# A change to a kernel

A Trainium2 kernel in raw Bass. Each change is traced through the code before it is run; then its result is given, and at the end why.

## The inputs

From the reference program:

~~~python
kernel_name = 'mk_flamingo_gated_d2_seqx_r4_3807a4'
~~~

The reference program's inputs, by name, type and shape:

~~~text
x: float32 [16, 256, 256]
ctx_1024: float32 [16, 256, 256]
g_xattn: float32 [2]
g_ffn: float32 [2]
L0_xattn_Wq: float32 [256, 256]
L0_xattn_bq: float32 [256]
L0_xattn_Wk: float32 [256, 256]
L0_xattn_bk: float32 [256]
L0_xattn_Wv: float32 [256, 256]
L0_xattn_bv: float32 [256]
L0_xattn_Wo: float32 [256, 256]
L0_xattn_bo: float32 [256]
L0_ffn_gate_w: float32 [8, 256]
L0_ffn_w1: float32 [8, 256, 896]
L0_ffn_w2: float32 [8, 896, 256]
L0_ffn_w3: float32 [8, 256, 896]
L1_xattn_Wq: float32 [256, 256]
L1_xattn_bq: float32 [256]
L1_xattn_Wk: float32 [256, 256]
L1_xattn_bk: float32 [256]
L1_xattn_Wv: float32 [256, 256]
L1_xattn_bv: float32 [256]
L1_xattn_Wo: float32 [256, 256]
L1_xattn_bo: float32 [256]
L1_ffn_router_weight: float32 [16, 256]
L1_ffn_e_bias: float32 [16]
L1_ffn_gate_w: float32 [16, 128, 256]
L1_ffn_up_w: float32 [16, 128, 256]
L1_ffn_down_w: float32 [16, 256, 128]
L1_ffn_sh_gate_w: float32 [256, 256]
L1_ffn_sh_up_w: float32 [256, 256]
L1_ffn_sh_down_w: float32 [256, 256]
~~~

## The kernel

This version passes the check below. Parts that the changes do not touch are left out, as marked.

~~~python
import math
from contextlib import ExitStack
import numpy as np
import concourse.bass as bass
from concourse import mybir
F32 = mybir.dt.float32
I32 = mybir.dt.int32
F16 = mybir.dt.float16
U32 = mybir.dt.uint32
ACT = mybir.ActivationFunctionType
ALU = mybir.AluOpType
AX = mybir.AxisListType
P = 128
D = 256
KT = D // P
B, S = 16, 256
TT = S // P
# ... lines 18 to 21 left out
H, DH = 16, 16
SLOT = 32
GH = P // SLOT
G = H // GH
# ... lines 26 to 40 left out
def flamingo_kernel(nc, a, out):
    def sb(name, shape, dt):
        return nc.alloc_sbuf_tensor(name, shape, dt)
# ... lines 44 to 54 left out
    ident16 = sb("ident16", [P, P], F16)
# ... lines 56 to 59 left out
    psum = nc.alloc_psum_tensor("ps", [P, 8, 512], F32)
# ... lines 61 to 72 left out
    masks = lb("max_masks", [P, 3 * P], F16)
# ... lines 74 to 81 left out
    PER = dict(xn=1, tx=1, tc=1, kp=1, qp=1, vp=1, sc=8, mx=8, av=4, ot=2, ont=1, y=1,
               xh=1, ch=1, kh=1, qh=1, vv=1, ex=8, take=2, oh=1,
               xl=1, cl=1, kl=1, ql=1, max=8, rd=2, on=2, ol=1, xnew=1, st=2, agg=2,
               krot=1, qrot=1, kf=1, qf=1, qdup=1, mask=8, neg=2)
    rope_only = ("krot", "qrot", "kf", "qf", "neg")
    asem = {k: sem("a_" + k) for k in PER}
# ... lines 88 to 148 left out
    def scale_ops(eng, c, k):
        var, r, h = mv[:, c, 1], rstd[:, c], nwt[:, c]
        if k == 0:
            return eng.tensor_scalar(var, var, EPS, None, ALU.add)
        if k == 1:
            return eng.tensor_scalar(r.bitcast(I32), var.bitcast(I32), -0.5, float(0x5f3759df), ALU.mult, ALU.add)
# ... lines 155 to 160 left out
        return eng.scalar_tensor_tensor(r, h, 1.5, r, ALU.add, ALU.mult)
# ... lines 162 to 174 left out
    def scale_step(dve, L, group, k):
# ... lines 176 to 180 left out
        scale_ops(nc.vector, slice(first * TT, end * TT), k).then_inc(in_scaled, 1)
    def pair_first(dve, L, p, k):
        if L or p or k:
            dve.wait_ge(scaled, PAIR_STEPS * (B // 2 * L + p) + k)
        if k == 0:
            dve.wait_ge(asem["agg"], 2 * B * L + 4 * (p + 1))
        scale_ops(nc.vector, slice(2 * p * TT, 2 * (p + 1) * TT), k).then_inc(scaled, 1)
    def pair_newton(pool, L, p, k):
        pool.wait_ge(scaled, PAIR_STEPS * (B // 2 * L + p) + k)
        c = slice(2 * p * TT, 2 * (p + 1) * TT)
# ... lines 191 to 199 left out
        elif k % 4 == 0:
            ins = pool.tensor_scalar(h, h, -0.5, 1.5, ALU.mult, ALU.add)
# ... lines 202 to 251 left out
        half = RT // TT * E0
# ... lines 253 to 260 left out
    def route_choose(dve, n, bank, part):
        V = nc.vector
        if part == 0:
            logits = psum[:, bank, 0:RT * E0].rearrange("p (t e) -> p t e", e=E0)
            dve.wait_ge(lg_done, n + 1)
            link(dve, V.tensor_reduce(r_mx[:, :], logits, AX.X, ALU.max))
            V.tensor_tensor(r_lg[:, :, :], logits, r_mx[:, :].unsqueeze(2).broadcast_to([P, RT, E0]),
                            ALU.subtract).then_inc(sh_ready, 1)
        if part == 1:
            dve.wait_ge(ex_ready, n + 1)
            link(dve, V.tensor_reduce(r_rs[:, :], r_pr[:, :, :], AX.X, ALU.add))
# ... lines 272 to 283 left out
        if part == 4:
# ... lines 285 to 288 left out
            V.tensor_tensor(r_msk[:, :, :], r_oh[:, 0, :, :], r_oh[:, 1, :, :], ALU.add).then_inc(m_ready, 1)
            for k in range(2):
                V.tensor_tensor(r_tmp[:, 1, k, :, :], r_oh[:, k, :, :], r_pr[:, :, :], ALU.mult)
    def route_place(dve, n, bank, part):
        V = nc.vector
        here = slice(n * RT, (n + 1) * RT)
        if part == 0:
# ... lines 296 to 303 left out
            link(dve, V.tensor_reduce(r_pk[:, :, :, :].rearrange("p a k t -> p (a k t)"),
                                      r_tmp[:, :, :, :, :].rearrange("p a k t e -> p (a k t) e"), AX.X, ALU.add))
        if part == 1:
            V.tensor_scalar(r_keep[:, :, :], r_pk[:, 0, :, :], float(CAP), None, ALU.is_le)
            link(dve, V.scalar_tensor_tensor(r_row[:, :, :], r_tf[:, :, :].rearrange("p t k -> p k t"), float(ROWS0),
                                             r_pk[:, 0, :, :], ALU.mult, ALU.add))
            link(dve, V.tensor_tensor(r_row[:, :, :], r_row[:, :, :],
                                      r_base[:, here].unsqueeze(1).broadcast_to([P, 2, RT]), ALU.add))
            link(dve, V.tensor_scalar(r_far[:, :, :], r_keep[:, :, :], -float(1 << 20), float(1 << 20),
                                      ALU.mult, ALU.add))
            V.tensor_tensor(r_sidx[:, :, here], r_row[:, :, :], r_far[:, :, :], ALU.add).then_inc(idx_ready, 1)
# ... lines 315 to 330 left out
    def set_buffers(pool, L, v, kT2, qT2, half):
        pool.memset(v[:, :, :, :, DH:SLOT], 1.0)
        pool.memset(kT2[:, :, :, DH:SLOT], 0.0)
        last = pool.memset(qT2[:, :, :, :, DH:SLOT], 0.0)
# ... lines 335 to 338 left out
        last = pool.memset(kT2[:, :, :, DH:DH + 1], 1.0)
        if L:
            last.then_inc(buffers_set, 1)
        if L == 0:
# ... lines 343 to 345 left out
            for u in range(3):
                pool.memset(qT2[:, u, 0, :, DH + 1:DH + 2], soft)
                pool.memset(qT2[:, u, 0, :, DH + 2:DH + 3], exact - soft)
            nc.gpsimd.affine_select(half[:, :], half[:, :], [[1, P]], ALU.is_ge, 0.5, base=0, channel_multiplier=-1)
    def setup(v, kT2, qT2, half, later):
# ... lines 351 to 365 left out
        def heads16(L, i):
            return raw[L][:, i, :, :].rearrange("p k (h r) -> p k h r", r=SLOT)[:, :, :, 0:DH]
        def split(L, i):
            t = layer_weights[L][i][:, :, :, :]
            return t.rearrange("p s k (h d) -> p s k h d", h=H) if i < 2 else t
        def bias_rows(L, i):
            return psum[:, 4 * L + 2 + i, :].rearrange("p (h r) -> p h r", r=SLOT)[:, :, 0:DH]
        with nc.Block() as block:
            @block.sync
            def _(sp):
                sp.dma_start(graw[:, :], a["gates"]).then_inc(consts_loaded, 16)
                sp.dma_start(ident32[:, :], a["ident"]).then_inc(consts_loaded, 16)
                for L in range(2):
                    counter = weights_in[L]
                    for i, k in enumerate(("bk", "bq")):
                        sp.dma_start(bcols[L][:, i, :], a[f"L{L}_{k}"]).then_inc(counter, 16)
                    for p0 in (0, SLOT):
                        sp.dma_start(brows[L][p0:p0 + 1, :], a[f"L{L}_bo"]).then_inc(counter, 16)
                    sp.dma_start(bvcs[L][:, :], a[f"L{L}_bv"]).then_inc(counter, 16)
                    for i, k in enumerate(("wk", "wq", "wv", "wo")):
# ... lines 386 to 389 left out
                sp.dma_start(masks[:, 0:2 * P], a["L1_masks"][:, 2:4, :].rearrange("p a n -> p (a n)"))\
                  .then_inc(weights_in[1], 16)
                sp.dma_start(masks[:, 2 * P:3 * P], a["L1_masks"][:, 2, :]).then_inc(weights_in[1], 16)
# ... lines 393 to 403 left out
            def _(pool):
# ... lines 405 to 411 left out
                for L in range(2):
# ... lines 413 to 416 left out
                    if L == 0:
                        set_buffers(pool, 0, v, kT2, qT2, half)
# ... lines 419 to 440 left out
            def _(act):
# ... lines 442 to 444 left out
                A(ident16[:, :], ident32[:, :], ACT.Copy)
                for L in range(2):
# ... lines 447 to 462 left out
                    for i, t in enumerate((bk, bq)):
# ... lines 464 to 467 left out
                    A(bhis[L][SLOT:SLOT + 1, 2, :], brows[L][SLOT:SLOT + 1, :], ACT.Copy).then_inc(b_hi, 1)
                act.wait_ge(r_T, 1)
                for i, t in enumerate((cos, sin)):
# ... lines 471 to 473 left out
            def _(dve):
                V = nc.vector
                dve.wait_ge(gate_set, 1)
                for L in range(2):
# ... lines 478 to 489 left out
                    for p0 in (0, SLOT):
                        row = brows[L][p0:p0 + 1, :]
                        last = V.scalar_tensor_tensor(row, row, gate[p0:p0 + 1, 2 * L:2 * L + 1],
                                                      psum[p0:p0 + 1, 4 * L, 0:D], ALU.mult, ALU.add)
                    last.then_inc(bo_sum, 1)
                    dve.wait_ge(b_hi, L + 1)
                    for i, t in enumerate((bk, bq)):
                        V.tensor_tensor(by_head(t[SLOT:SLOT + 1, :]), bias_rows(L, i)[SLOT:SLOT + 1],
                                        by_head(bhis[L][SLOT:SLOT + 1, i, :]), ALU.subtract)
                    V.tensor_tensor(bo[SLOT:SLOT + 1, :], brows[L][SLOT:SLOT + 1, :], bhis[L][SLOT:SLOT + 1, 2, :],
# ... lines 500 to 518 left out
    def open_route1():
        for name, shape, dt in (("space", [P, XB1 * ROWS_T + 2 * 2 * WE1], F16), ("halves", [P, 2, RT, 2, D], F16), ("gather_weight", [P, NT, K1], F32),
# ... lines 521 to 535 left out
            r1[name] = r1_stack.enter_context(nc.sbuf_tensor("r1_" + name, shape, dt))
# ... lines 537 to 541 left out
    def route1_tables(dve):
        V, iota = nc.vector, r1["iota"]
# ... lines 544 to 549 left out
        for c in range(TILES1 // E1):
            last = V.tensor_scalar(r1["tile_no"][:, c * E1:(c + 1) * E1], iota[:, :], float(c * E1), None, ALU.add)
        link1(dve, last)
    def route1_choose(dve, n, part):
        V = nc.vector
# ... lines 555 to 557 left out
        if part == 0:
            dve.wait_ge(sg_ready, n + 1)
            if n < 2:
                link1(dve, V.tensor_scalar(s, s, 1.0, None, ALU.add))
                link1(dve, V.reciprocal(s, s))
            link1(dve, V.tensor_tensor(sc[:, :, :], s, r1["e_bias"][:, :].unsqueeze(1).broadcast_to([P, RT, E1]), ALU.add))
# ... lines 564 to 570 left out
            link1(dve, V.tensor_tensor(g1[:, :], g1[:, :], g2[:, :], ALU.add))
        if part == 1:
# ... lines 573 to 579 left out
            link1(dve, V.tensor_tensor(gt[:, :, :, :], gt[:, :, :, :], eq[:, :, :, :], ALU.add))
            link1(dve, V.tensor_reduce(rank[:, :, :], gt[:, :, :, :], AX.X, ALU.add))
            link1(dve, V.tensor_scalar(rank[:, :, :], rank[:, :, :], 1.5, None, ALU.is_lt))
        if part == 2:
# ... lines 584 to 586 left out
            link1(dve, V.tensor_scalar(sc[:, :, :], sc[:, :, :], 0.0, None, ALU.add))
# ... lines 588 to 594 left out
        if part == 4:
# ... lines 596 to 599 left out
            link1(dve, V.tensor_reduce(r1["chosen"][:, :, :], oh[:, :, :, :].rearrange("p t k e -> p t e k"), AX.X, ALU.add))
            V.tensor_copy(r1["chosen16"][:, :, :], r1["chosen"][:, :, :]).then_inc(m1_ready, 1)
    def route1_place(dve, n, part):
        V = nc.vector
        here = slice(n * RT, (n + 1) * RT)
        pos, tiles, end, first, erow = r1["positions"], r1["tiles"], r1["end"], r1["first"], r1["expert_row"]
        pick, oh, tw, den, tef = r1["picked"], r1["one_hot"], r1["weight"], r1["sum"], r1["tile_f"]
        if part == 0:
# ... lines 608 to 610 left out
            link1(dve, V.tensor_reduce(tiles[:, :], r1["begun"][:, :, :], AX.X, ALU.add))
            link1(dve, V.tensor_tensor(r1["part"][:, :, :], r1["up_to"][:, :, :],
                                       tiles[:, :].unsqueeze(1).broadcast_to([P, E1, E1]), ALU.mult))
            link1(dve, V.tensor_reduce(end[:, :], r1["part"][:, :, :], AX.X, ALU.add))
            link1(dve, V.tensor_tensor(first[:, :], end[:, :], tiles[:, :], ALU.subtract))
        if part == 1:
            link1(dve, V.scalar_tensor_tensor(erow[:, :, :], first[:, :].unsqueeze(1).broadcast_to([P, RT, E1]), float(P),
                                              pos[:, 0:RT * E1].rearrange("p (t e) -> p t e", e=E1), ALU.mult, ALU.add))
            link1(dve, V.tensor_tensor(pick[:, :, :, :], oh[:, :, :, :],
                                       erow[:, :, :].unsqueeze(2).broadcast_to([P, RT, K1, E1]), ALU.mult))
            link1(dve, V.tensor_reduce(r1["row"][:, :, :], pick[:, :, :, :], AX.X, ALU.add))
            V.tensor_scalar(r1["routed_row"][:, here, :], r1["row"][:, :, :], -1.0, None, ALU.add).then_inc(rows_ready, 1)
        if part == 2:
            link1(dve, V.tensor_tensor(r1["past"][:, :, :], end[:, :].unsqueeze(1).broadcast_to([P, TILES1, E1]),
                                       r1["tile_no"][:, :].unsqueeze(2).broadcast_to([P, TILES1, E1]), ALU.is_le))
            link1(dve, V.tensor_reduce(tef[:, :], r1["past"][:, :, :], AX.X, ALU.add))
        if part == 3:
# ... lines 628 to 631 left out
            link1(dve, V.tensor_reduce(r1["packed"][:, :], by_group, AX.X, ALU.add))
# ... lines 633 to 635 left out
        if part == 4:
            link1(dve, V.tensor_reduce(tw[:, :, :], pick[:, :, :, :], AX.X, ALU.add))
            link1(dve, V.tensor_reduce(den[:, :], tw[:, :, :], AX.X, ALU.add))
            link1(dve, V.tensor_scalar(den[:, :], den[:, :], 1e-20, None, ALU.add))
# ... lines 640 to 649 left out
    def route1_positions(pe, n, bank):
        pe.wait_ge(m1_ready, n + 1)
        mm, tri, msk = nc.tensor.matmul, r1["tri"], r1["chosen16"]
        pos = psum[:, bank, 128:256]
        mm(pos, tri[:, 0, :], msk[:, :, :].rearrange("p t e -> p (t e)"), start=True, stop=False)
        for s in range(1, RT):
            mm(pos[:, s * E1:], tri[:, 1, :], msk[:, 0:RT - s, :].rearrange("p t e -> p (t e)"),
               start=False, stop=s == RT - 1)
        for t in range(RT):
            last = mm(psum[:, bank, 256:256 + E1], tri[:, 1, :], msk[:, t, :], start=t == 0, stop=t == RT - 1)
        return last
    def take_positions1(act, n, bank):
        if n:
            act.wait_ge(rows_ready, n)
        nc.scalar.activation(r1["positions"][:, :], psum[:, bank, 128:128 + RT * E1 + E1], ACT.Copy).then_inc(pos1_out, 1)
    def route1_scatter(pool, n, j, halves):
        t, k = j // K1, j % K1
        pool.indirect_dma_start(routed[n], bass.IndirectOffsetOnAxis(ap=r1["routed_row"][:, n * RT + t, k:k + 1], axis=0),
                                halves[:, t, :, :].rearrange("p s d -> p (s d)"), None,
                                bounds_check=ROUTED - 1, oob_is_err=False).then_inc(sent1[n], 16)
    w1_in = [sem("m1_shared_weights_in"), sem("m1_routed_weights_in")]
    def rows_of(r):
        return r1["space"][:, r % XB1 * ROWS_T:(r % XB1 + 1) * ROWS_T].rearrange("p (t d) -> p t d", t=QT)
    def shared_weights():
        return r1["space"][:, XB1 * ROWS_T:].rearrange("p (s e n) -> p s e n", s=2, e=2)
    def load_routed_rows(sp, r):
        r0 = r % GROUPS1 * QT * P
        sp.dma_start(rows_of(r), routed[r // GROUPS1][r0:r0 + QT * P, :].rearrange("(t p) d -> p t d", p=P))\
          .then_inc(x_in[r % XB1], 16)
    def gather(pool, yb, m, t, k, rows=EXPERT_ROWS):
        if m >= NB and t == 0 and k == 0:
            pool.wait_ge(combined, 4 * (m - NB + 1))
        pool.indirect_dma_start(yb[:, m % NB, t, k, :], None, expert_out[0:rows, :],
                                bass.IndirectOffsetOnAxis(ap=gidx[:, m * TT + t, k:k + 1], axis=0))\
            .then_inc(got[m % NB], 16)
    def combine(dve, yb, m, k):
        if k == 0:
            dve.wait_ge(got[m % NB], 64 * (m // NB + 1))
        else:
            dve.wait_ge(combined, 4 * m + 2)
        for t in range(TT):
            xt = x[:, m * TT + t, :]
            nc.vector.scalar_tensor_tensor(xt, yb[:, m % NB, t, k, :], gw[:, m * TT + t, k:k + 1], xt,
                                           ALU.mult, ALU.add).then_inc(combined, 1)
    def attention(L):
        stack = ExitStack()
        def sb(name, shape, dt):
            return stack.enter_context(nc.sbuf_tensor(f"a{L}_{name}", shape, dt))
        causal_band = L == 1
        SPAN = 3 * P if causal_band else 2 * S
        xin = sb("ctx_in", [P, 2, TT, D], F32)
        xn = sb("xn", [P, 2, TT, D], F32)
        xT = sb("xT", [P, 2, KT, S], F16)
        cT = sb("cT", [P, 2, KT, S], F16)
        wk, wq, wv, wo, bk, bq, bo = layer_weights[L]
        kT1 = sb("kT1", [P, TT, H, SLOT], F16)
        kT2 = sb("kT2", [P, TT, H, SLOT], F16)
        qT1 = sb("qT1", [P, TT, H, SLOT], F16)
        qT2 = sb("qT2", [P, 3, TT, H, SLOT], F16)
        K1 = sb("K1", [P, 4, G, S], F16)
        K2 = sb("K2", [P, 4, G, S], F16)
        Q1 = sb("Q1", [P, 4, G, S], F16)
        Q2 = sb("Q2", [P, G, S], F16)
        v = sb("v_ext", [P, 4, TT, H, SLOT], F32)
        pr = sb("probs", [P, 2, GH, SPAN], F32)
        o = sb("o_slots", [P, G, S], F32)
        on = sb("o_norm", [P, TT, D], F32)
        rd = sb("recip_den", [P, TT, H], F32)
        oT = sb("oT", [P, 2, KT, S], F16)
        stt = sb("row_stats", [P, TT, 6], F32)
        if causal_band:
            kf = sb("k_rotated", [P, TT, D], F32)
# ... lines 722 to 728 stand in the diff
        else:
            half = sb("half_above", [P, P], F32)
        if causal_band:
            yb = r1["space"][:, 0:NB * TT * 2 * D * 2].bitcast(F32)\
                .rearrange("p (n t k d) -> p n t k d", n=NB, t=TT, k=2)
        if not causal_band:
            setup(v, kT2, qT2, half, dict(probs=pr, o=o, ctx=xin, xn=xn, on=on, K1=K1))
        waited_for = {}
        def need(eng, name, m, k=0):
            if 0 <= m < B:
                value = (m if name in rope_only else B * L + m) * PER[name] + k + 1
                if waited_for.get((eng, name), 0) < value:
                    waited_for[eng, name] = value
                    eng.wait_ge(asem[name], value)
        def need_slots(eng, name, m):
            if 0 <= m < B:
                value = 32 * ((B * L + m) // 4 + 1)
                if waited_for.get((eng, name, m % 4), 0) < value:
                    waited_for[eng, name, m % 4] = value
                    eng.wait_ge(slots_in[name][m % 4], value)
        def need_q2(eng, m, k):
            if 0 <= m < B and waited_for.get((eng, "q2", k), 0) < 32 * (B * L + m + 1):
                waited_for[eng, "q2", k] = 32 * (B * L + m + 1)
                eng.wait_ge(q2_in[k], 32 * (B * L + m + 1))
        def need_latest(eng, *events):
            for name, m, k in events:
                if 0 <= m < B:
                    need(eng, name, m, k)
                    return
        def step(s):
            return s // 2, s % 2
        SC = psum[:, 0:2, :]
        MX = psum[:, 2:4, :]
        with nc.Block() as block:
            @block.sync
            def _(sp):
                def load(m):
                    need(sp, "tc", m - 2)
                    sp.dma_start(xin[:, m % 2, :, :], ctx_dram[m, :, :, :]).then_inc(ctx_in[m % 2], 16)
                def to_slots(m, src, dst, counter):
                    need(sp, "sc", m - 4, 7)
                    need(sp, "max", m - 4, 7)
                    for t in range(TT):
                        sp.dma_start_transpose(dst[:, m % 4, :, t * P:(t + 1) * P],
                                               src[:, t, :, :].rearrange("p h r -> p (h r)"))\
                          .then_inc(slots_in[counter][m % 4], 16)
                def slots_of_k(m):
                    need(sp, "kh", m)
                    to_slots(m, kT1, K1, "k1")
                    need(sp, "kl", m)
                    to_slots(m, kT2, K2, "k2")
                def half_of_q2(m, k):
                    if causal_band:
                        need(sp, "neg", m, k)
                    else:
                        need(sp, "max", m, 4 * k + 3)
                    need(sp, "qdup", m)
                    need(sp, "sc", m - 1, 4 * k + 3)
                    for t in range(TT):
                        sp.dma_start_transpose(Q2[:, 2 * k:2 * k + 2, t * P:(t + 1) * P],
                                               qT2[:, m % 3, t, k * 8:(k + 1) * 8, :].rearrange("p h r -> p (h r)"))\
# ... lines 790 to 798 left out
                else:
                    for m, k in enumerate(("w1", "w3", "w2")):
# ... lines 801 to 804 left out
                    if causal_band and 0 <= i + 2 < B:
                        slots_of_k(i + 2)
                    if 2 <= i + 5 < B:
                        load(i + 5)
                    if 0 <= i + 1 < B:
                        half_of_q2(i + 1, 0)
                    if not causal_band and i < 2:
                        if i == -3:
                            sp.wait_ge(zero_set, 1)
                        for c in (2 * i + 6, 2 * i + 7):
                            sp.dma_start(disp[c * P * 8:(c + 1) * P * 8, :].rearrange("(p t) d -> p (t d)", p=P),
                                         r_xT[:, :, :].rearrange("p c s -> p (c s)")).then_inc(r_ready, 16)
                    if i + 3 < B:
                        need(sp, "qh", i + 3)
                        need(sp, "ql", i + 3)
                        to_slots(i + 3, qT1, Q1, "q1")
                        if not causal_band:
                            slots_of_k(i + 3)
                if causal_band:
                    sp.wait_ge(combined, 4 * B)
                    sp.dma_start(shared_weights(), w16[:, :, E1:E1 + 2, :]).then_inc(w1_in[0], 16)
                    sp.wait_ge(sent1[0], RT * 4 * 16)
                    for r in range(XB1):
                        load_routed_rows(sp, r)
            @block.tensor
            def _(pe):
                mm = nc.tensor.matmul
                def input_transposes(m, bank, src, counter):
                    for c in range(KT):
                        for t in range(TT):
                            last = nc.tensor.transpose(psum[:, bank, c * S + t * P:c * S + (t + 1) * P],
                                                       src[:, m % 2, t, c * P:(c + 1) * P], ident32[:, :])
                    last.then_inc(asem[counter], 1)
                def project(t, bank, src, wt, bias, counter):
                    k = 0
                    for c in range(KT):
                        for xs_, ws_ in ((0, 0), (0, 1), (1, 0)):
                            last = mm(psum[:, bank, t * D:(t + 1) * D], src[:, xs_, c, t * P:(t + 1) * P],
                                      wt[:, ws_, c, :], start=k == 0, stop=bias is None and k == 5)
                            k += 1
                    if bias is not None:
                        last = mm(psum[:, bank, t * D:(t + 1) * D], ones[:, :], bias[:, :], start=False, stop=True)
                    if t == TT - 1:
                        last.then_inc(asem[counter], 1)
                def scores_and_maxima(i, s):
                    scoring, maxing = 0 <= i < B, 0 <= i + 1 < B
                    g, jp = step(s)
                    ja = [2 * jp, 2 * jp + 1]
                    jb = [2 * (1 - jp), 2 * (1 - jp) + 1]
                    u, w_ = i % 4, (i + 1) % 4
                    if scoring:
                        need_slots(pe, "k1", i)
                        need_slots(pe, "q1", i)
                        need_slots(pe, "k2", i)
                        need_q2(pe, i, g // 2)
                        need_latest(pe, ("ex", i, s - 1) if s else ("ex", i - 1, 7))
                        if causal_band:
                            for b_ in range(2):
                                mm(SC[:, b_, 0:SPAN], ident16[:, :], key_masks[:, :], start=True, stop=False)
                    if maxing:
# ... lines 865 to 873 stand in the diff
                        for b_, j in enumerate(ja):
                            r = slice(j * SLOT, (j + 1) * SLOT)
                            lhs, rhs = (K2[:, u], Q2[:, :, :]) if second else (K1[:, u], Q1[:, u])
                            last = mm(SC[:, b_, c0:c0 + S - q0], lhs[r, g, kt * P:(kt + 1) * P], rhs[r, g, q0:S],
                                      start=not second and not causal_band,
                                      stop=second and (kt == TT - 1 or not causal_band), tile_position=(j * SLOT, 0))
                        if kt == TT - 1 and second:
                            last.then_inc(asem["sc"], 1)
                    def maximum(t):
                        k1_ = (t + 1) * P if causal_band else S
                        c0 = t * P if causal_band else t * S
# ... lines 885 to 891 stand in the diff
                        if scoring:
                            score(kt, False)
                        if maxing:
                            maximum(kt)
                        if scoring:
                            score(kt, True)
                def values(i, g):
                    need(pe, "ex" if causal_band else "mask", i, 2 * g + 1)
                    need(pe, "vv", i)
                    need_latest(pe, ("take", i, g // 2 - 1) if g >= 2 else ("take", i - 1, 1))
                    for kt in range(TT):
                        q0 = kt * P if causal_band else 0
                        for j in range(GH):
                            last = mm(psum[j * SLOT:(j + 1) * SLOT, 6, (g % 2) * S + q0:(g % 2 + 1) * S],
                                      v[:, i % 4, kt, g * GH + j, :], pr[:, g % 2, j, kt * S:(kt + 1) * S - q0],
                                      start=kt == 0, stop=kt == TT - 1, tile_position=(0, j * SLOT))
                    last.then_inc(asem["av"], 1)
                def tokens_of_o(m, t):
                    need(pe, "take", m, 1)
                    if t:
                        need(pe, "on", m, 0)
                    else:
                        need(pe, "xnew", m - 1)
                    for g in range(G):
                        last = nc.tensor.transpose(psum[:, 7, g * P:(g + 1) * P], o[:, g, t * P:(t + 1) * P],
                                                   ident32[:, :])
                    last.then_inc(asem["ot"], 1)
                def columns_of_o(m):
                    need(pe, "on", m, 1)
                    for c in range(KT):
                        for t in range(TT):
                            last = nc.tensor.transpose(psum[:, 7, c * S + t * P:c * S + (t + 1) * P],
                                                       on[:, t, c * P:(c + 1) * P], ident32[:, :])
                    last.then_inc(asem["ont"], 1)
                taken = [0, 0, 0]
                def bank4_free():
                    if taken[0]:
                        pe.wait_ge(xT_out, B * L + taken[0])
                    if taken[1]:
                        pe.wait_ge(sg_ready if L else sh_ready, taken[1])
                    if taken[2] and L:
                        pe.wait_ge(pos1_out, taken[2])
                    elif taken[2]:
                        pe.wait_ge(pos_read, 2 * taken[2])
                def route(i, s):
                    if s in (2, 6) and i % 2 and 0 <= i - 5 < ROUTED_SEQS[L]:
                        q = i - 5 + s // 4
                        need(pe, "xl", i + 3)
                        if s == 6:
                            need(pe, "qrot" if causal_band else "ql", i + 3)
                        bank4_free()
                        route_transposes(pe, L, q, 4)
                        taken[0] = q + 1
                    if s == 2 and i % 4 == 0 and 0 <= i // 4 - 2 < (2 if L else 3):
                        n = i // 4 - 2
                        need(pe, "xl", i + 3)
                        bank4_free()
                        if L:
                            pe.wait_ge(xT_out, B + 4 * (n + 1))
                            pe.wait_ge(ld1, 80)
# ... lines 952 to 1021 left out
            def _(act):
                A = nc.scalar.activation
                def exp(i, s):
# ... lines 1025 to 1027 left out
                    A(pr[:, g % 2, 2 * jp:2 * jp + 2, :], SC[:, :, 0:SPAN], ACT.Exp,
                      scale=1.0 / math.sqrt(DH)).then_inc(asem["ex"], 1)
                def upper(dst, bank, counter):
                    A(dst, psum[:, bank, :].rearrange("p (c s) -> p c s", c=KT), ACT.Copy).then_inc(asem[counter], 1)
# ... lines 1032 to 1035 left out
                def take(m, k):
                    need(act, "av", m, 2 * k + 1)
                    need(act, "ot", m - 1, 1)
                    A(o[:, 2 * k:2 * k + 2, :], psum[:, 6, :].rearrange("p (g s) -> p g s", g=2), ACT.Copy)\
                     .then_inc(asem["take"], 1)
                bank_of = {b_: psum[:, b_, :].rearrange("p (a d) -> p a d", d=DH) for b_ in (4, 5)}
                def upper_k(m):
                    need(act, "kf" if causal_band else "kp", m)
                    need_slots(act, "k1", m - 1)
                    A(slots_of(kT1).rearrange("p a (u d) -> p a u d", u=2),
                      (heads_of(kf) if causal_band else bank_of[5]).unsqueeze(2).broadcast_to([P, TT * H, 2, DH]),
                      ACT.Copy).then_inc(asem["kh"], 1)
                def upper_q(m):
# ... lines 1049 to 1051 left out
                    A(slots_of(qT2[:, m % 3])[:, :, 0:DH], heads_of(qf) if causal_band else bank_of[4], ACT.Copy)\
                     .then_inc(asem["qdup"], 1)
                    A(slots_of(qT1)[:, :, 0:DH], heads_of(qf) if causal_band else bank_of[4], ACT.Copy)\
                     .then_inc(asem["qh"], 1)
                def norm(m):
# ... lines 1057 to 1063 left out
                    last.then_inc(asem["xn"], 1)
# ... lines 1065 to 1085 left out
                for i in range(-3, B + 2):
                    for s in range(8):
# ... lines 1088 to 1094 left out
                        if s == 0:
# ... lines 1096 to 1099 left out
                            if x2:
                                need(act, "vp", i + 2)
                                need(act, "av", i - 2, 3)
                                A(v[:, (i + 2) % 4].rearrange("p t h r -> p (t h) r")[:, :, 0:DH], bank_of[5],
                                  ACT.Copy).then_inc(asem["vv"], 1)
# ... lines 1105 to 1127 left out
            def _(pool):
                def mask(i, s):
# ... lines 1130 to 1133 left out
                    pool.tensor_tensor(two, two, half[:, :].unsqueeze(1).unsqueeze(1).broadcast_to([P, 2, 2, P]),
                                       ALU.mult).then_inc(asem["mask"], 1)
                kslots = [t.rearrange("p t h r -> p (t h) r") for t in (kT1, kT2)]
                def lower_k(m):
                    need(pool, "kh", m)
                    need_slots(pool, "k2", m - 1)
                    pool.tensor_tensor(kslots[1][:, :, 0:DH], kf[:, :, :].rearrange("p t (h d) -> p (t h) d", d=DH),
                                       kslots[0][:, :, 0:DH], ALU.subtract).then_inc(asem["kl"], 1)
                def lower_q(m):
                    need(pool, "qh", m)
                    need_slots(pool, "q1", m - 1)
                    first = qT1[:, :, :, :].rearrange("p t h r -> p (t h) r")
                    pool.tensor_tensor(first[:, :, DH:SLOT], qf[:, :, :].rearrange("p t (h d) -> p (t h) d", d=DH),
                                       first[:, :, 0:DH], ALU.subtract).then_inc(asem["ql"], 1)
                def sums(m, f_, r_, rot, ready):
                    need(pool, rot, m)
                    pool.tensor_tensor(f_[:, :, :], f_[:, :, :], r_[:, :, :], ALU.add).then_inc(asem[ready], 1)
                def newton(i, s):
                    if i % 2 == 0 and 0 <= i // 2 - 2 < 8 - L and s >= 4:
                        for k in range(2 + 14 * (s - 4) // 4, 2 + 14 * (s - 3) // 4):
                            pair_newton(pool, L, i // 2 - 2, k)
                def route(i, s):
                    if i % 2 and 0 <= i - 5 < ROUTED_SEQS[L] and s in (4, 7):
                        route_lower(pool, L, i - 5 + s // 7)
                    if not L and i in ROUTE_SCATTER:
                        n, j, count = ROUTE_SCATTER[i]
                        if count == 8:
                            route_scatter(pool, n, j + s)
                        elif s % 2:
                            route_scatter(pool, n, j + s // 2)
                    if L and i in ROUTE_SCATTER1:
                        n, j = ROUTE_SCATTER1[i]
                        if j + s == 0:
                            pool.wait_ge(rows_ready, n + 1)
                            pool.wait_ge(x_lo, B + 4 * (n + 1))
                        need(pool, "sc", i, s)
                        route1_scatter(pool, n, j + s, r1["halves"][:, n])
                if causal_band:
                    set_buffers(pool, 1, v, kT2, qT2, None)
                for i in range(-3, B + 3):
                    for s in range(8):
                        if 0 <= i < B and not causal_band:
                            mask(i, s)
                        route(i, s)
                        newton(i, s)
                        if causal_band and i in GATHER_AT:
                            two = len(GATHER_AT[i]) == 2
                            if two:
                                gather(pool, yb, GATHER_AT[i][s // 4], s // 2 % 2, s % 2)
                            elif s % 2:
                                gather(pool, yb, GATHER_AT[i][0], s // 4, s // 2 % 2)
                        x3, x2 = 0 <= i + 3 < B, 0 <= i + 2 < B
                        if s == 1 and x2 and causal_band:
                            lower_k(i + 2)
                        if x3 and causal_band:
                            if s == 5:
                                sums(i + 3, qf, qr, "qrot", "qf")
                            if s == 6:
                                lower_q(i + 3)
                            if s == 7:
                                sums(i + 3, kf, kr, "krot", "kf")
            @block.vector
            def _(dve):
                V = nc.vector
                def maximum(m, s):
                    g, jp = step(s)
                    need(dve, "mx", m, s)
                    h0 = g * GH + 2 * (1 - jp)
# ... lines 1202 to 1209 stand in the diff
                    last.then_inc(asem["max"], 1)
# ... lines 1211 to 1219 stand in the diff
                def rotate(m, bank, f_, r_, proj, counter, last_read):
                    need(dve, proj, m)
                    need(dve, last_read, m - 1)
                    by_head = psum[:, bank, :].rearrange("p (t h d) -> p t h d", t=TT, d=DH)
                    f4 = f_[:, :, :].rearrange("p t (h d) -> p t h d", d=DH)
                    r4 = r_[:, :, :].rearrange("p t (h d) -> p t h d", d=DH)
                    def table(t_, c0, c1):
                        return t_[:, :, c0:c1].unsqueeze(2).broadcast_to([P, TT, H, c1 - c0])
                    h8 = DH // 2
                    V.tensor_tensor(f4, by_head, table(cos, 0, DH), ALU.mult)
                    V.tensor_tensor(r4[:, :, :, 0:h8], by_head[:, :, :, h8:DH], table(sin, 0, h8), ALU.mult)
                    V.tensor_tensor(r4[:, :, :, h8:DH], by_head[:, :, :, 0:h8], table(sin, h8, DH), ALU.mult)\
                     .then_inc(asem[counter], 1)
                def reciprocals(m, t):
                    need(dve, "ot", m, t)
                    heads = psum[:, 7, :].rearrange("p (h r) -> p h r", r=SLOT)
                    V.reciprocal(rd[:, t, :], heads[:, :, DH]).then_inc(asem["rd"], 1)
                def normalise(m, t):
                    heads = psum[:, 7, :].rearrange("p (h r) -> p h r", r=SLOT)
                    need(dve, "rd", m, t)
                    V.tensor_tensor(on[:, t, :].rearrange("p (h d) -> p h d", h=H), heads[:, :, 0:DH],
                                    rd[:, t, :].unsqueeze(2).broadcast_to([P, H, DH]), ALU.mult)\
                     .then_inc(asem["on"], 1)
                bank_of = {b_: psum[:, b_, :].rearrange("p (a d) -> p a d", d=DH) for b_ in (4, 5)}
                slots = {k: t[:, :, :, :].rearrange("p t h r -> p (t h) r")
                         for k, t in (("k1", kT1), ("k2", kT2), ("q1", qT1))}
                def route(i, s):
                    n = i // 4 - 2
                    if L and (i, s) == (1, 7):
                        route1_tables(dve)
                    if not L and i % 4 == 0 and 0 <= n < 3 and 3 <= s:
                        route_choose(dve, n, 4, s - 3)
                    if not L and i in ROUTE_PLACE and 3 <= s < 6:
                        route_place(dve, *ROUTE_PLACE[i], s - 3)
                    if L and 0 <= n < 2 and 4 <= 8 * (i % 4) + s < 9:
                        route1_choose(dve, n, 8 * (i % 4) + s - 4)
                    if L and 0 <= n < 2 and 20 <= 8 * (i % 4) + s < 25:
                        route1_place(dve, n, 8 * (i % 4) + s - 20)
                for i in range(-3, B + 3):
                    for s in range(8):
                        x3, x1 = 0 <= i + 3 < B, 0 <= i + 1 < B
                        o1, o2, o3 = 0 <= i - 1 < B, 0 <= i - 2 < B, 0 <= i - 3 < B
                        if s == 3 and o2:
                            need(dve, "y", i - 2)
                            both = x[:, (i - 2) * TT:(i - 1) * TT, :]
                            V.tensor_tensor(both, psum[:, 7, :].rearrange("p (t d) -> p t d", t=TT), both, ALU.add)\
                             .then_inc(asem["xnew"], 1)
                        if s in (4, 6) and o1:
                            reciprocals(i - 1, s // 2 - 2)
                        if x1:
                            maximum(i + 1, s)
                        if s in (4, 6) and o1:
                            normalise(i - 1, s // 2 - 2)
                        if s == 0 and o2:
                            need(dve, "oh", i - 2)
                            lower(oT[:, 1], 7, oT[:, 0], "ol")
                        if s == 1 and x3:
                            need(dve, "xh", i + 3)
                            lower(xT[:, 1], 4, xT[:, 0], "xl")
                        if s == 2 and o3:
                            need(dve, "xnew", i - 3)
                            need(dve, "agg", i - 4, 1)
                            for t in range(TT):
                                V.bn_stats(stt[:, t, :], x[:, (i - 3) * TT + t, :]).then_inc(asem["st"], 1)
                        if s == 3 and o3:
                            for t in range(TT):
                                need(dve, "st", i - 3, t)
                                V.bn_aggr(mv[:, (i - 3) * TT + t, :], stt[:, t, :]).then_inc(asem["agg"], 1)
# ... lines 1288 to 1292 left out
                        if s == 5 and x3 and not causal_band:
                            need(dve, "qh", i + 3)
                            V.tensor_tensor(slots["q1"][:, :, DH:SLOT], bank_of[4], slots["q1"][:, :, 0:DH],
                                            ALU.subtract).then_inc(asem["ql"], 1)
                        if s == 7 and x3 and causal_band:
                            rotate(i + 3, 5, kf, kr, "kp", "krot", "kl")
                        if s == 7 and x3 and not causal_band:
                            need(dve, "kh", i + 3)
                            need_slots(dve, "k2", i + 2)
                            V.tensor_tensor(slots["k2"][:, :, 0:DH], bank_of[5], slots["k1"][:, :, 0:DH],
                                            ALU.subtract).then_inc(asem["kl"], 1)
# ... lines 1304 to 1330 left out
    def moe0():
# ... lines 1332 to 1344 left out
        HALF = WP0 // 2
# ... lines 1346 to 1379 left out
        with nc.Block() as block:
# ... lines 1381 to 1456 left out
            def _(pe):
                mm = nc.tensor.matmul
                def hidden(v):
# ... lines 1460 to 1466 left out
                    for m in range(2):
                        k = 0
                        for d_ in range(KT):
                            for ws_, xs_ in ((0, 0), (0, 1), (1, 0)):
                                last = mm(psum[:, v % HB, m * CH:(m + 1) * CH],
# ... lines 1472 to 1475 left out
                def down(v):
# ... lines 1477 to 1485 left out
                    for t in range(CT):
                        k = 0
                        for hs_, ws_ in ((0, 0), (0, 1), (1, 0)):
                            last = mm(psum[:, 4 + 2 * (q % 2) + t, 0:D], hT[:, hs_, f_, t * P:(t + 1) * P],
# ... lines 1490 to 1504 left out
            def _(act):
                A = nc.scalar.activation
                def weights(e, i):
                    m, cols = i // 2, slice(i % 2 * HALF, (i % 2 + 1) * HALF)
# ... lines 1509 to 1511 left out
                    A(wh[:, e % 2, 0, m, cols], wl[:, m, cols], ACT.Copy).then_inc(w_hi, 1)
# ... lines 1513 to 1544 left out
            def _(dve):
                V = nc.vector
                def weights(e, i):
                    m, cols = i // 2, slice(i % 2 * HALF, (i % 2 + 1) * HALF)
                    dve.wait_ge(w_hi, e * 6 + i + 1)
                    V.tensor_tensor(wh[:, e % 2, 1, m, cols], wl[:, m, cols], wh[:, e % 2, 0, m, cols],
# ... lines 1551 to 1596 left out
    def moe1():
# ... lines 1598 to 1609 left out
        def sb(name, shape, dt):
            return stack.enter_context(nc.sbuf_tensor("m1_" + name, shape, dt))
# ... lines 1612 to 1665 left out
        with nc.Block() as block:
# ... lines 1667 to 1732 left out
            def _(pe):
                mm = nc.tensor.matmul
# ... lines 1735 to 1756 left out
                def turn_rows(l, half):
# ... lines 1758 to 1778 left out
                    for t in range(2):
                        for k in range(2 * KT):
                            last = tr(rows_turned(l, half)[:, (2 * k + t) * P:(2 * k + t + 1) * P],
                                      tile[2 * half + t][:, k * P:(k + 1) * P], ident16[:, :])
                    last.then_inc(xp_done, 1)
                def shared_hidden(j, i):
# ... lines 1785 to 1791 left out
                    for m in range(2):
                        k = 0
                        for d_ in range(KT):
                            for ws_, xs_ in ((0, 0), (0, 1), (1, 0)):
                                w0 = (m * KT + d_) * P
                                last = mm(psum[:, 2 * i + m, :], ws[:, ws_, i, w0:w0 + P],
# ... lines 1798 to 1800 left out
                def down(l, products):
                    for half in range(2):
                        if l:
                            pe.wait_ge(y_out, 2 * l - 1 + half)
                        for t in (2 * half, 2 * half + 1):
                            k, total = 0, 3 * len(products)
                            for u, experts in products:
                                for hs_, ws_ in ((0, 0), (0, 1), (1, 0)):
                                    w2 = ws[:, ws_, experts[t], 2 * KT * P:WE] if isinstance(experts[t], int) else \
                                        wh[:, ws_, bass.ds(experts[t], 1), 2 * KT * P:WE].rearrange("p a n -> p (a n)")
                                    last = mm(psum[:, 6 + half, (t % 2) * D:(t % 2 + 1) * D],
# ... lines 1812 to 1822 left out
                def routed_hidden(r, half, experts):
# ... lines 1824 to 1826 left out
                    for t in (2 * half, 2 * half + 1):
                        k = 0
                        for d_ in range(KT):
                            for xs_, ws_ in ((0, 0), (0, 1), (1, 0)):
                                both = wh[:, ws_, bass.ds(experts[t], 1), 0:2 * KT * P]\
                                    .rearrange("p a (m c n) -> p (a m) c n", m=2, c=KT)[:, :, d_, :]
                                last = mm(psum[:, n % 3, t % 2 * 2 * P:(t % 2 + 1) * 2 * P],
# ... lines 1834 to 1837 left out
                def turn(r):
# ... lines 1839 to 1841 left out
                    for half in range(2):
                        for t in range(QT):
                            last = tr(turned[:, (half * QT + t) * P:(half * QT + t + 1) * P],
                                      hm[:, r % 2, half, t * P:(t + 1) * P], ident16[:, :])
# ... lines 1846 to 2014 left out
            def _(dve):
# ... lines 2016 to 2050 left out
                def combine(pair):
# ... lines 2052 to 2054 left out
                    for k in range(K1):
                        for t in range(2):
                            nt = 2 * pair + t
                            V.scalar_tensor_tensor(x[:, nt, :], yb[:, nt % GB, k, :], gw[:, nt, k:k + 1], x[:, nt, :],
                                                   ALU.mult, ALU.add).then_inc(used, 1)
                        dve.wait_ge(used, 2 * K1 * pair + 2 * (k + 1))
                def add_job(j):
                    l = place_of_job(j)
                    for half in range(2):
                        dve.wait_ge(y_done, 2 * l + half + 1)
                        for t in (2 * half, 2 * half + 1):
                            nt = j * QT + t
                            last = V.scalar_tensor_tensor(x[:, nt, :], psum[:, 6 + half, (t % 2) * D:(t % 2 + 1) * D],
                                                          gate[:, 3:4], x[:, nt, :], ALU.mult, ALU.add)
# ... lines 2069 to 2129 left out
def _slots(w):
    w = w.reshape(KT, P, G, GH, 1, DH)
    w = np.broadcast_to(w, (KT, P, G, GH, SLOT // DH, DH))
# ... lines 2133 to 2135 left out
def _constants():
    c = {"ident": np.eye(P, dtype=np.float32)}
    r = np.arange(P) % SLOT
# ... lines 2139 to 2142 left out
    a_, b_ = np.arange(P)[:, None], np.arange(P)[None, :]
    masks = np.zeros((2, P, 4, P), np.float16)
    masks[0, :, 0] = np.where(a_ > b_, soft, rest)
    off = np.float16(-60000.0)
    masks[1, :, 0] = np.where(a_ > b_, off, 0)
    masks[1, :, 1] = np.where(a_ < b_, off, 0)
    masks[1, :, 2] = masks[1, :, 0].T
    masks[1, :, 3] = masks[1, :, 1].T
    k2 = np.zeros((2, GH, SLOT, GH, G, S), np.float16)
    mrows = np.zeros((2, P, TT, G, GH, SLOT), np.float32)
# ... lines 2153 to 2158 left out
    for L in range(2):
        c[f"L{L}_masks"] = masks[L]
        c[f"L{L}_k2rows"] = k2[L].reshape(P, GH, G, S)
        c[f"L{L}_mrows"] = mrows[L].reshape(P, TT, G, P)
    half = DH // 2
# ... lines 2164 to 2169 left out
    row = np.arange(P) % DH
# ... lines 2171 to 2173 left out
def _layout(inputs):
# ... lines 2175 to 2178 left out
    for L in range(2):
# ... lines 2180 to 2184 left out
        for k in ("bq", "bk"):
            dup = np.broadcast_to(w[k].reshape(G, GH, 1, DH), (G, GH, SLOT // DH, DH))
# ... lines 2187 to 2212 left out
~~~

## The check

Each version is built for the chip and then run in the instruction-level simulator with its race detector on. The run must end, and the outputs must be finite and agree with the reference within bounds. A version can fail by a data race, a semaphore race, a deadlock, NaN or inf, wrong values, a read of memory that it has not written, or a refusal by the build. The simulator fills memory that was never written with NaN and refuses most reads of bytes that still belong to an earlier tile.

## Change 1, to the kernel above

~~~diff
--- before.py
+++ after.py
@@ -722,7 +722,8 @@
             kr = sb("k_swapped", [P, TT, D], F32)
             qf = sb("q_rotated", [P, TT, D], F32)
             qr = sb("q_swapped", [P, TT, D], F32)
-            bmax = sb("block_max", [P, H, 3], F32)
+            bmax = sb("neg_max", [P, TT, H], F32)
+            masked = sb("masked_scores", [P, 2, SPAN], F32)
             rows_xn[1] = sb("rows_xn", [P, 2, TT, D], F32)
             rows_xT[1] = sb("rows_xT32", [P, KT, RT * P], F32)
             row_halves[1] = r1["halves"]
@@ -865,9 +866,6 @@
                         need_slots(pe, "k1", i + 1)
                         need_slots(pe, "q1", i + 1)
                         need_latest(pe, ("max", i + 1, s - 1) if s else ("max", i, 7))
-                        if causal_band:
-                            for b_ in range(2):
-                                mm(MX[:, b_, 0:SPAN], ident16[:, :], masks[:, :], start=True, stop=False)
                     def score(kt, second):
                         q0 = kt * P if causal_band else 0
                         c0 = kt * S
@@ -885,7 +883,7 @@
                         for b_, j in enumerate(jb):
                             r = slice(j * SLOT, (j + 1) * SLOT)
                             last = mm(MX[:, b_, c0:c0 + k1_], Q1[r, w_, g, t * P:(t + 1) * P], K1[r, w_, g, 0:k1_],
-                                      start=not causal_band, stop=t == TT - 1 or not causal_band, tile_position=(j * SLOT, 0))
+                                      start=True, stop=True, tile_position=(j * SLOT, 0))
                         if t == TT - 1:
                             last.then_inc(asem["mx"], 1)
                     for kt in range(TT):
@@ -1202,8 +1200,10 @@
                     if causal_band:
                         if s % 4 == 0:
                             need_latest(dve, ("neg", m, s // 4 - 1) if s else ("neg", m - 1, 1))
-                        last = V.tensor_reduce(bmax[:, h0:h0 + 2, :], MX[:, :, 0:SPAN].rearrange("p h (b k) -> p h b k", k=P),
-                                               AX.X, ALU.max, negate=True)
+                        for b_ in range(2):
+                            for t, cols in enumerate((slice(0, P), slice(P, SPAN))):
+                                last = V.tensor_tensor_reduce(masked[:, b_, cols], MX[:, b_, cols], masks[:, cols], -1.0, 3.0e38,
+                                                              ALU.add, ALU.min, bmax[:, t, h0 + b_:h0 + b_ + 1])
                     else:
                         last = V.tensor_reduce(qT2[:, m % 3, :, h0:h0 + 2, DH].rearrange("p t h -> p h t"),
                                                MX.rearrange("p h (t k) -> p h t k", t=TT), AX.X, ALU.max, negate=True)
@@ -1211,9 +1211,7 @@
                     if causal_band and s % 4 == 3:
                         half = slice(s // 4 * 8, s // 4 * 8 + 8)
                         need(dve, "max", m, s)
-                        V.tensor_copy(qT2[:, m % 3, 0, half, DH], bmax[:, half, 0])
-                        V.tensor_tensor(qT2[:, m % 3, 1, half, DH], bmax[:, half, 1], bmax[:, half, 2], ALU.min)\
-                         .then_inc(asem["neg"], 1)
+                        V.tensor_copy(qT2[:, m % 3, :, half, DH], bmax[:, :, half]).then_inc(asem["neg"], 1)
                 def lower(dst, bank, hi, counter):
                     V.tensor_tensor(dst, psum[:, bank, :].rearrange("p (c s) -> p c s", c=KT), hi, ALU.subtract)\
                      .then_inc(asem[counter], 1)
~~~

### Trace

1. Hunks in order.
   - Hunk 1, SBUF of `attention(1)`: `bmax` goes from `[P, H, 3]` F32 (192 bytes a partition) to `[P, TT, H]` (128 bytes). `masked` `[P, 2, SPAN]` F32 is new (2·384·4 = 3072 bytes).
   - Hunk 2, PE: the two matmuls that put `masks` into `MX[:, b_, 0:SPAN]` (PSUM banks 2 and 3) are removed.
   - Hunk 3, PE: the maxima matmuls now have `start=True, stop=True`.
   - Hunk 4, DVE: one `tensor_reduce` becomes four `tensor_tensor_reduce` a step, reading `MX` and `masks`, writing `masked` and one `bmax` column each. The last carries `asem["max"]`.
   - Hunk 5, DVE: a copy plus a min become one `tensor_copy` into `qT2[:, m % 3, :, half, DH]`, carrying `asem["neg"]`.

2. Hunk 1, space. Growth is 3072 − 64 = 3008 bytes a partition. Many allocations, those of `r1` and the persistent buffers among them, are in left-out lines, so the total cannot be formed. The new name `masked_scores` appears nowhere else in print. A residual build risk remains.

3. Hunk 2, waits removed with the block. The removed lines hold two `mm` calls and no wait. `need_slots(pe, "k1", i + 1)`, `need_slots(pe, "q1", i + 1)` and `need_latest(pe, ("max", i + 1, s - 1) if s else ("max", i, 7))` stay. PE therefore still overwrites banks 2 and 3 only after the previous step's `max`.

4. Hunk 3, is the PSUM accumulation still right? In a step, `jb` has two row groups, each with its own bank through `b_`.
   - t=0: `k1_` = 128, `c0` = 0, columns 0:128.
   - t=1: `k1_` = 256, `c0` = 128, columns 128:384.

   Each matmul is a complete group. The second `start=True` in a bank clears written-bits over the whole bank, but the Trainium skill's PSUM page states that it clears bits and not data. The t=0 columns keep their scores, and nothing accumulates on them afterwards. All 384 columns read are written each step, so no stale or NaN column is read.

5. Row tiles in one bank. At s=0 (g=0, jp=0) `jb` = [2, 3]: j=2 goes to bank 2, j=3 to bank 3. At s=1 `jb` = [0, 1] goes to the same banks, after `max` of s=0. That event follows DVE's read of s=0's matmuls, so different row tiles never meet in one bank.

6. Hunk 4, is the mask the same function of query and key? `masks[:, 0:2P]` holds host masks 2 and 3; `masks[:, 2P:3P]` holds host mask 2 again.
   - Host mask 2 is `masks[1, :, 0].T`: −60000 where key b > query a.
   - Host mask 3 is `masks[1, :, 1].T`: −60000 where b < a.

   Columns 0:128 are query tile 0 against keys 0–127 (causal). Columns 128:256 are query tile 1 against keys 0–127 (band edge), and 256:384 the causal diagonal. An identity matmul with `ident16` added exactly these. The slices `slice(0, P)` and `slice(P, SPAN)` pair each score column with the same mask column.

7. Arithmetic. Per partition each op forms (score + mask)·(−1) and folds with min from 3.0e38. That is −max over the tile's keys. The old form took −max per 128-key block and then min over blocks 1 and 2, giving the same −max over 256 columns. The diagonal key is always unmasked, so the result is an ordinary score. 3.0e38 is below the fp32 maximum and always loses to a finite value.

8. Operand legality. `MX[:, b_, cols]` is [128, 128] or [128, 256] fp32 in PSUM; `masks[:, cols]` has the same shape in fp16 SBUF. There is one PSUM tensor input only, as the skill's PSUM page requires. Output `masked[:, b_, cols]` matches in shape and is SBUF fp32. The accumulator operand `bmax[:, t, h0 + b_:h0 + b_ + 1]` is [128, 1]. The positional order scale, initial, op0, op1, accumulator reads coherently, though no printed call of this builder confirms it.

9. Who writes `masks` before DVE reads them, and is that ordered? The writers are SP's DMAs counted on `weights_in[1]`. DVE reads after `need(dve, "mx", m, s)`, an event from PE matmuls. Suppose PE's ordering for its former read of `masks` came from a wait at the head of its own block: DVE would inherit it through `mx`. If it came from the setup block, it covers the later block on all engines. The actual wait is in left-out lines, and the removed block did not contain it.

10. Reuse of `masked`. Step s writes four disjoint regions: two `b_` by two column ranges. Step s+1 rewrites them after `need(dve, "mx", m, s+1)`. That increment comes from PE after its wait on `max` of step s, which sits on the fourth op of DVE's strict FIFO. For m=0, s=0 nothing precedes. Across m→m+1, PE waits `("max", i, 7)`. Nobody reads `masked`.

11. `bmax` write-after-read. At s=0 and s=4 the kept line `need_latest(dve, ("neg", m, s // 4 - 1) if s else ("neg", m - 1, 1))` waits for the copy that read it.
   - Steps 0–3 give h0 = 2, 0, 6, 4, filling heads 0–7.
   - Steps 4–7 give 10, 8, 14, 12, filling heads 8–15.

   Each half's copy finds 2·8 columns written.

12. `bmax` read-after-write. The copy at s=3 follows `need(dve, "max", m, s)`, the completion of the last of that step's four ops. The earlier three precede it on the FIFO, and earlier steps' ops are behind earlier `max` values. The last op is b_=1, t=1, and `last` names it, so `max` still rises once a step: 8 an item, matching `PER`. DVE does not read the accumulator column before that wait.

13. Hunk 5, shapes and counts. `qT2[:, m % 3, :, half, DH]` is [P, 2, 8] and `bmax[:, :, half]` is [P, 2, 8]: t on t, head on head. Fp32 to fp16 conversion is the same as before. `neg` rises once a half, 2 an item as `PER` says, so `half_of_q2` waiting `need(sp, "neg", m, k)` sees 1 and 2 at m=0 and 31 and 32 at m=15. Both tiles are written by the instruction that increments, so SP's transposes see both.

14. PSUM bank conflict. DVE's four reads end before `max`, and PE writes banks 2 and 3 only after it. ACT's printed `exp` reads `SC`, banks 0 and 1.

15. Weighing. No printed line gives a race, a stuck wait or a changed value. The riskiest access is DVE's repeated write of `masked` beside its read of banks 2 and 3. It is closed by PE's `need_latest(pe, ("max", i + 1, s - 1) ...)` together with `need(dve, "mx", m, s)`. What is left is 3008 bytes of SBUF and the unconfirmed builder call. The forecast is a pass.

Verdict before the run: it passes the check (chance of passing: 83 in 100).

### Result

The version passed the check. It also gave the right result on a Trainium2 chip.

## Why change 1 passed

A near version failed with a data race:

~~~text
RaceCondition: Single-core race (core 0)
WRITE(a1_masked_scores) without proper synchronization with prior op WRITE(a1_masked_scores) which is DVE instruction #1423, but this WRITE is only synchronized with DVE instructions through #1417.
[cut]
~~~

From that version to this one:

~~~diff
--- before.py
+++ after.py
@@ -724,5 +724,5 @@
             qr = sb("q_swapped", [P, TT, D], F32)
             bmax = sb("neg_max", [P, TT, H], F32)
-            masked = sb("masked_scores", [P, SPAN], F32)
+            masked = sb("masked_scores", [P, 2, SPAN], F32)
             rows_xn[1] = sb("rows_xn", [P, 2, TT, D], F32)
             rows_xT[1] = sb("rows_xT32", [P, KT, RT * P], F32)
@@ -1203,5 +1203,5 @@
                         for b_ in range(2):
                             for t, cols in enumerate((slice(0, P), slice(P, SPAN))):
-                                last = V.tensor_tensor_reduce(masked[:, cols], MX[:, b_, cols], masks[:, cols], -1.0, 3.0e38,
+                                last = V.tensor_tensor_reduce(masked[:, b_, cols], MX[:, b_, cols], masks[:, cols], -1.0, 3.0e38,
                                                               ALU.add, ALU.min, bmax[:, t, h0 + b_:h0 + b_ + 1])
                     else:
~~~

The likeliest break was the discarded elementwise output. `maximum` issues four `V.tensor_tensor_reduce` a step on DVE with no wait between them, and each must write `masked`. The line `masked = sb("masked_scores", [P, 2, SPAN], F32)`, used as `masked[:, b_, cols]`, gives them four disjoint regions: two `b_`, each with columns 0:128 and 128:384.

The next step rewrites those regions only after `need(dve, "mx", m, s)`. PE raises `mx` after its own `need_latest(pe, ("max", i + 1, s - 1) if s else ("max", i, 7))`, and `max` rides on the fourth op. So writes in different steps are ordered by semaphores.

In the near version `masked[:, cols]` had no `b_`. The `b_ = 1` ops then rewrote the `b_ = 0` bytes within one step. The message reports a WRITE of `a1_masked_scores` against the prior WRITE, #1423, with synchronization reaching only #1417. Likely the pair is the `b_ = 0` and `b_ = 1` writes of one column range; the message does not number the second op.

The rule comes from the message: the checker wants an explicit order between overlapping writes even when both are on DVE. No printed line reads `masked`, so chip harm from the near version is unlikely; not run.

The trace in hindsight. The forecast was right. Step 10 decided it: four disjoint regions within a step, and the `max`/`mx` chain between steps.

Step 15 is incomplete, not false: the waits it names, PE's `need_latest` and `need(dve, "mx", m, s)`, close the repeated write of the same bytes between steps. Inside a step the `b_` index keeps the writes apart, as step 10 says and the near version shows.

Step 11 is false in "waits for the copy that read it". At s=4 the wait is on `("neg", m, 0)`, the copy of heads 0–7, while steps 4–7 write heads 8–15. Their reader was the earlier `("neg", m - 1, 1)`, which that wait covers. At s=0 it is the same: the wait is on `("neg", m - 1, 1)`, the copy of heads 8–15, while steps 0–3 write heads 0–7, whose reader was the earlier `("neg", m - 1, 0)`, also covered.

Steps 2 and 9 rested on left-out lines, step 8 on an unconfirmed argument order. The pass settles the space, the load of `masks` and the builder call.

To carry over. When a reduce is replaced by several fused ops that also write a discarded elementwise output, check that the ops issued between two waits write disjoint bytes of that scratch. The race detector flagged overlapping writes on one engine although no printed line reads them.
